# A change to a kernel

A Trainium2 kernel in Tile for eight cores. Each change is traced through the code before it is run; then its result is given, and at the end why.

## The inputs

From the reference program:

~~~python
kernel_name = 'mk_seq_postln_d1_jaxref_r4_ce4fcf'
_drawn_inputs = setup_float32
def setup_float32(seed: int=0):
    np.random.seed(seed)
    _w = jnp.asarray
    def _L0_attn_setup():
        import jax, jax.numpy as jnp
        import numpy as np
        B, N, D = (2, 512, 256)
        H, FD, HD = (16, 16, 64)
        ENC = 128
        EPS = 1e-12
        RD = 4.0
        RRD = 2.0
        R2 = float(np.sqrt(2.0))
        def taylor_exp(x):
            x2 = (x[..., :, None] * x[..., None, :]).reshape(*x.shape[:-1], FD * FD) / R2
            return jnp.concatenate([jnp.ones_like(x[..., :1]), x / RRD, x2 / RD], axis=-1)
        key = jax.random.key(0)
        ks = jax.random.split(key, 7)
        s = 1.0 / np.sqrt(D)
        x = jax.random.normal(ks[0], (B, N, D), dtype=jnp.float32)
        Wq = jax.random.normal(ks[1], (H * FD, D), dtype=jnp.float32) * s
        Wk = jax.random.normal(ks[2], (H * FD, D), dtype=jnp.float32) * s
        Wv = jax.random.normal(ks[3], (H * HD, D), dtype=jnp.float32) * s
        Wk_enc = jax.random.normal(ks[4], (H * FD, D), dtype=jnp.float32) * s
        Wv_enc = jax.random.normal(ks[5], (H * HD, D), dtype=jnp.float32) * s
        Wout = jax.random.normal(ks[6], (D, H * HD), dtype=jnp.float32) * s
        return {'x': x, 'Wq': Wq, 'Wk': Wk, 'Wv': Wv, 'Wk_enc': Wk_enc, 'Wv_enc': Wv_enc, 'Wout': Wout}
    _L0_attn_in = _L0_attn_setup()
    def _L0_ffn_setup():
        import jax, jax.numpy as jnp
        import numpy as np
        E, H, I = (8, 256, 1024)
        B, S = (4, 512)
        key = jax.random.key(0)
        k0, k1, k2, k3 = jax.random.split(key, 4)
        s = 0.02
        return {'hidden_states': jax.random.normal(k0, (B, S, H), dtype=jnp.float32), 'w1': jax.random.normal(k1, (E, H, I), dtype=jnp.float32) * s, 'b1': jnp.zeros((E, I), dtype=jnp.float32), 'w2': jax.random.normal(k2, (E, I, H), dtype=jnp.float32) * s, 'b2': jnp.zeros((E, H), dtype=jnp.float32), 'wr': jax.random.normal(k3, (H, E), dtype=jnp.float32) * s, 'br': jnp.zeros((E,), dtype=jnp.float32)}
    _L0_ffn_in = _L0_ffn_setup()
    _d = {'L0_attn_x': _L0_attn_in['x'], 'L0_attn_Wq': _L0_attn_in['Wq'], 'L0_attn_Wk': _L0_attn_in['Wk'], 'L0_attn_Wv': _L0_attn_in['Wv'], 'L0_attn_Wk_enc': _L0_attn_in['Wk_enc'], 'L0_attn_Wv_enc': _L0_attn_in['Wv_enc'], 'L0_attn_Wout': _L0_attn_in['Wout'], 'L0_ffn_w1': _L0_ffn_in['w1'], 'L0_ffn_b1': _L0_ffn_in['b1'], 'L0_ffn_w2': _L0_ffn_in['w2'], 'L0_ffn_b2': _L0_ffn_in['b2'], 'L0_ffn_wr': _L0_ffn_in['wr'], 'L0_ffn_br': _L0_ffn_in['br']}
    _x0 = _d['L0_attn_x']
    _d['L0_attn_x'] = jax.random.normal(jax.random.fold_in(jax.random.key(0), 1), (8, 512, 256), dtype=_x0.dtype)
    del _x0
    return _d
def setup_float32(seed=0):
    import zlib
    import numpy as np
    out = dict(_drawn_inputs(seed))
    spreads = {'L0_ffn_b1': (0.0, 0.409), 'L0_ffn_b2': (0.0, 0.1), 'L0_ffn_br': (0.0, 0.1)}
    factors = {}
    for name, (base, spread) in spreads.items():
        noise = np.random.default_rng([zlib.crc32(name.encode()), seed]).standard_normal(out[name].shape)
        drawn = base * np.exp(spread * noise) if base else spread * noise
        out[name] = jnp.asarray(drawn.astype(out[name].dtype))
    for name, factor in factors.items():
        out[name] = (out[name] * factor).astype(out[name].dtype)
    return out
def setup_inputs():
    return {k: jnp.asarray(v).astype(jnp.bfloat16) for k, v in setup_float32(0).items()}
~~~

## The kernel

This version passes the check below.

~~~python
from collections import deque
import concourse.bass as bass
from concourse import mybir
from concourse.masks import make_identity
from concourse.replica_groups import PhysicalAddress, get_dma_mask_from_physical, logical_to_physical_core_id
DT = mybir.dt
AF = mybir.ActivationFunctionType
ALU = mybir.AluOpType
BF = DT.bfloat16
F32 = DT.float32
AX = mybir.AxisListType
P = 128
NT = 4
D = 256
H = 16
HD = 64
E = 8
I = 1024
def input_shard_spec():
    return {"L0_attn_x": (("core_a", "core_b", "hbm"), None, None)}
def kernel(tc, ins, outs):
    nc = tc.nc
    out = outs[0]
    from contextlib import ExitStack
    with ExitStack() as st:
        cp = st.enter_context(tc.tile_pool(name="const", bufs=1))
        wk = st.enter_context(tc.tile_pool(name="work", bufs=2))
        ps = st.enter_context(tc.tile_pool(name="psum", bufs=2, space=bass.MemoryType.PSUM))
        body(tc, nc, ins, out, cp, wk, ps)
def body(tc, nc, ins, out, cp, wk, ps):
    V, S, G, T = nc.vector, nc.scalar, nc.gpsimd, nc.tensor
    x_d = ins["L0_attn_x"]
    g = lambda n: ins["L0_" + n][:]
    def ct(shape, dt, name):
        return cp.tile(shape, dt, name=name)
    uid = [0]
    def psS(dt=F32, shape=None):
        uid[0] += 1
        return ps.tile(shape or [P, 1024], dt, name=f"S{uid[0]}", tag="S", bufs=2)
    def psY(dt=F32, shape=None):
        uid[0] += 1
        return ps.tile(shape or [P, 512], dt, name=f"Y{uid[0]}", tag="Y", bufs=3)
    def psM(dt=F32, shape=None):
        uid[0] += 1
        return ps.tile(shape or [P, 512], dt, name=f"M{uid[0]}", tag="M", bufs=1)
    x_tok = ct([P, NT, D], BF, "x_tok")
    nc.sync.dma_start(out=x_tok[:], in_=x_d[0].rearrange("(t p) d -> p t d", p=P))
    stg = cp.tile([P, 8192], BF, name="stg", tag="stg")
    def sub(off, n, k):
        return stg[:, off:off + n * k].rearrange("p (n k) -> p n k", k=k)
    wq, wkk, wke = sub(0, 2, D), sub(512, 2, D), sub(1024, 2, D)
    wv, wve, wo = sub(1536, 8, D), sub(3584, 8, D), sub(5632, 2, 1024)
    for t_, n_ in ((wq, "attn_Wq"), (wkk, "attn_Wk"), (wke, "attn_Wk_enc")):
        nc.sync.dma_start(out=t_[:], in_=g(n_).rearrange("(t p) d -> p t d", p=P))
    nc.sync.dma_start(out=wve[:], in_=g("attn_Wv_enc").rearrange("(t p) d -> p t d", p=P))
    nc.sync.dma_start(out=wv[:], in_=g("attn_Wv").rearrange("(t p) d -> p t d", p=P))
    nc.sync.dma_start(out=wo[:], in_=g("attn_Wout").rearrange("(t p) d -> p t d", p=P))
    wr = ct([P, 2, E], BF, "wr")
    nc.sync.dma_start(out=wr[:], in_=g("ffn_wr").rearrange("(t p) e -> p t e", p=P))
    br_p = ct([P, E], BF, "br_p")
    G.memset(br_p[:], 0.0)
    nc.sync.dma_start(out=br_p[0:1, :], in_=g("ffn_br").rearrange("(o e) -> o e", o=1))
    b1_p = ct([P, I], BF, "b1_p")
    G.memset(b1_p[:], 0.0)
    nc.sync.dma_start(out=b1_p[0:E, :], in_=g("ffn_b1"))
    b2_p = ct([P, D], BF, "b2_p")
    G.memset(b2_p[:], 0.0)
    nc.sync.dma_start(out=b2_p[0:E, :], in_=g("ffn_b2"))
    w1 = [ct([P, 2, I], BF, f"w1_{e}") for e in range(E)]
    w2 = [ct([P, 8, D], BF, f"w2_{e}") for e in range(E)]
    for e in range(E):
        nc.sync.dma_start(out=w1[e][:], in_=g("ffn_w1")[e].rearrange("(k p) i -> p k i", p=P))
        nc.sync.dma_start(out=w2[e][:], in_=g("ffn_w2")[e].rearrange("(k p) d -> p k d", p=P))
    ident = ct([P, P], BF, "ident")
    make_identity(nc, ident[:])
    ones = ct([P, P], BF, "ones")
    V.memset(ones[:], 1.0)
    tri = ct([P, P], BF, "tri")
    G.affine_select(tri[:], ones[:], pattern=[[1, P]], compare_op=ALU.is_ge, fill=0.0, base=0, channel_multiplier=-1)
    tris = ct([P, P], BF, "tris")
    G.affine_select(tris[:], ones[:], pattern=[[1, P]], compare_op=ALU.is_ge, fill=0.0, base=-1, channel_multiplier=-1)
    hm = ct([P, 8], F32, "hm")
    V.memset(hm[:], 1.0)
    G.affine_select(hm[:], hm[:], pattern=[[-16, 8]], compare_op=ALU.is_ge, fill=0.0, base=0, channel_multiplier=1)
    G.affine_select(hm[:], hm[:], pattern=[[16, 8]], compare_op=ALU.is_ge, fill=0.0, base=15, channel_multiplier=-1)
    mhalf = ct([P, 1], F32, "mhalf")
    V.memset(mhalf[:], -0.5)
    iota_i = ct([P, 512], DT.int32, "iota_i")
    G.iota(iota_i[:], pattern=[[1, 512]], base=0, channel_multiplier=0)
    iota_h = ct([P, 512], DT.float16, "iota_h")
    V.tensor_copy(iota_h[:], iota_i[:])
    iota8 = ct([P, E], F32, "iota8")
    V.tensor_copy(iota8[:], iota_i[:, 0:E])
    cyc = [0]
    def evac(dst, src):
        cyc[0] += 1
        if cyc[0] % 2:
            V.tensor_copy(dst, src)
        else:
            S.copy(dst, src)
    xT = ct([P, 2, 512], BF, "xT")
    def trans(pairs, dst):
        t = psM(BF, [P, 1024]) if cyc[0] % 2 else psY(BF, [P, 1024])
        for i_, s_ in enumerate(pairs):
            T.transpose(t[:, i_ * P:(i_ + 1) * P], s_, ident[:])
        evac(dst, t[:, 0:len(pairs) * P].rearrange("p (a b) -> p a b", b=P))
    trans([x_tok[:, t, dk * P:(dk + 1) * P] for dk in range(2) for t in range(NT)],
          xT[:].rearrange("p a (t b) -> p (a t) b", b=P))
    wqT = ct([P, 2, D], BF, "wqT")
    wkT = ct([P, 2, D], BF, "wkT")
    wkeT = ct([P, 2, D], BF, "wkeT")
    for s_, d_ in ((wq, wqT), (wkk, wkT), (wke, wkeT)):
        trans([s_[:, t, dk * P:(dk + 1) * P] for dk in range(2) for t in range(2)],
              d_[:].rearrange("p a (t b) -> p (a t) b", b=P))
    qf = ct([P, 2, 512], BF, "qf")
    kT = ct([P, 2, 512], BF, "kT")
    keT = ct([P, 2, P], BF, "keT")
    qm = [wk.tile([P, 8, 512], BF, name=f"qm{t}", tag="big") for t in range(2)]
    for t in range(2):
        for w_, d_, n_ in ((wqT, qf, 512), (wkeT, keT, P), (wkT, kT, 512)):
            p_ = psY()
            for dk in range(2):
                T.matmul(p_[:, 0:n_], lhsT=w_[:, dk, t * P:(t + 1) * P], rhs=xT[:, dk, 0:n_], start=dk == 0, stop=dk == 1)
            evac(d_[:, t, :], p_[:, 0:n_])
        for h in range(8):
            V.tensor_scalar(qm[t][:, h, :], qf[:, t, :], hm[:, h:h + 1], None, ALU.mult)
    wvx = cp.tile([P, 2, 2, 1024], BF, name="wvx", tag="wvx")
    wvT, wveT = wvx[:, 0], wvx[:, 1]
    for s_, d_ in ((wve, wveT), (wv, wvT)):
        for dk in range(2):
            trans([s_[:, t, dk * P:(dk + 1) * P] for t in range(8)], d_[:, dk, :].rearrange("p (t b) -> p t b", b=P))
    vt = [ct([P, H, 65], BF, f"v{m}") for m in range(5)]
    vc = [vt[0]] + [ct([P, H, 65], BF, f"vc{m}") for m in range(1, 4)]
    for m in range(5):
        G.memset(vt[m][:, :, 64:65], 1.0)
        p_ = psS()
        w_ = wveT if m == 0 else wvT
        tt = 0 if m == 0 else m - 1
        for hf in range(2):
            for dk in range(2):
                T.matmul(p_[:, hf * 512:(hf + 1) * 512], lhsT=xT[:, dk, tt * P:(tt + 1) * P],
                         rhs=w_[:, dk, hf * 512:(hf + 1) * 512], start=dk == 0, stop=dk == 1)
        evac(vt[m][:, :, 0:64], p_[:].rearrange("p (h e) -> p h e", e=64))
        if 1 <= m <= 3:
            G.tensor_tensor(vc[m][:], vc[m - 1][:], vt[m][:], ALU.add)
    WO = ct([P, 8, 264], BF, "WO")
    IW = ct([P, 2, 264], BF, "IW")
    lc = ct([P, 2, E], F32, "lc")
    def wout_prep():
        for dk in range(2):
            trans([wo[:, dk, k * P:(k + 1) * P] for k in range(8)], WO[:, :, dk * P:(dk + 1) * P])
        p_ = psM()
        for k in range(8):
            for dk in range(2):
                T.matmul(p_[:, k * E:(k + 1) * E], lhsT=wo[:, dk, k * P:(k + 1) * P], rhs=wr[:, dk, :], start=dk == 0, stop=dk == 1)
        for dk in range(2):
            T.matmul(p_[:, 64:72], lhsT=ones[:], rhs=wr[:, dk, :], start=dk == 0, stop=dk == 1)
        T.matmul(p_[:, 72:80], lhsT=ones[:], rhs=br_p[:], start=True, stop=True)
        V.tensor_copy(WO[:, :, 256:264], p_[:, 0:64].rearrange("p (k e) -> p k e", e=E))
        V.tensor_copy(lc[:], p_[:, 64:80].rearrange("p (k e) -> p k e", e=E))
        G.memset(IW[:], 0.0)
        for dk in range(2):
            G.tensor_copy(IW[:, dk, dk * P:(dk + 1) * P], ident[:])
            G.tensor_copy(IW[:, dk, 256:264], wr[:, dk, :])
    b2T = ct([P, 2, E], F32, "b2T")
    def b2_prep():
        p_ = psM()
        for dk in range(2):
            T.matmul(p_[:, dk * E:(dk + 1) * E], lhsT=b2_p[:, dk * P:(dk + 1) * P], rhs=ident[:, 0:E], start=True, stop=True)
        V.tensor_copy(b2T[:], p_[:, 0:16].rearrange("p (k e) -> p k e", e=E))
    esel = cp.tile([P, E, 512], BF, name="esel", tag="wvx")
    V.tensor_copy(esel[:], ident[:, 0:E].unsqueeze(2).broadcast_to([P, E, 512]))
    wout_prep()
    b2_prep()
    yn = [wk.tile([P, 1024], BF, name=f"yn{j}", tag="yn", bufs=2) for j in range(NT)]
    x1 = ct([P, NT, D], F32, "x1")
    x1b = ct([P, NT, D], BF, "x1b")
    oh = ct([P, NT, 2, E], BF, "oh")
    gate = ct([P, NT], F32, "gate")
    dl = ct([P, NT], F32, "dl")
    fill = deque()
    Atiles = {}
    def do_fill(budget):
        while fill and budget > 0:
            c_, f_ = fill.popleft()
            f_()
            budget -= c_
    def score_unit(j, t, m):
        s_ = psS()
        k_ = keT[:, t, :] if m == 0 else kT[:, t, (m - 1) * P:m * P]
        for q_ in range(2):
            T.matmul(s_[:, q_ * 512:(q_ + 1) * 512], lhsT=k_, rhs=qm[t][:, 4 * q_:4 * q_ + 4, j * P:(j + 1) * P],
                     start=True, stop=True)
        uid[0] += 1
        a_ = wk.tile([P, 8, P], BF, name=f"A{uid[0]}", tag="A", bufs=14)
        S.activation(a_[:], s_[:].rearrange("p (h n) -> p h n", n=P), AF.Square, bias=1.0, scale=0.25)
        if m == j + 1:
            G.affine_select(a_[:], a_[:], pattern=[[0, 8], [1, P]], compare_op=ALU.is_ge, fill=0.0, base=0, channel_multiplier=-1)
        Atiles[(j, t, m)] = a_
    def av_group(j, t, half):
        y_ = psY()
        yv = y_[:, 0:260].rearrange("p (h e) -> p h e", e=65)
        h0 = t * 8 + half * 4
        def consts():
            T.matmul(y_[:, 0:260], lhsT=ones[:], rhs=vc[j][:, h0:h0 + 4, :], start=True, stop=False, skip_group_check=True)
            T.matmul(y_[:, 0:260], lhsT=tri[:], rhs=vt[j + 1][:, h0:h0 + 4, :], start=False, stop=False, skip_group_check=True)
        fill.append((230, consts))
        def head(i_):
            def f():
                for m in range(j + 2):
                    T.matmul(yv[:, i_, :], lhsT=Atiles[(j, t, m)][:, half * 4 + i_, :], rhs=vt[m][:, h0 + i_, :],
                             start=False, stop=m == j + 1, skip_group_check=True)
            return f
        for i_ in range(4):
            fill.append((30 * (j + 2), head(i_)))
        def norm():
            z_ = wk.tile([P, 4], F32, name=f"z{j}_{t}_{half}", tag="z", bufs=4)
            V.tensor_scalar(z_[:], yv[:, :, 64], 2e-12, None, ALU.add)
            V.reciprocal(z_[:], z_[:])
            V.tensor_tensor(yn[j][:, h0 * 64:(h0 + 4) * 64].rearrange("p (h e) -> p h e", e=64), yv[:, :, 0:64],
                            z_[:].unsqueeze(2).broadcast_to([P, 4, 64]), ALU.mult)
        fill.append((0, norm))
    def post(j):
        yT = wk.tile([P, 8, P], BF, name=f"yT{j}", tag="yT", bufs=2)
        def tr():
            t_ = psM(BF, [P, 1024])
            for k in range(8):
                T.transpose(t_[:, k * P:(k + 1) * P], yn[j][:, k * P:(k + 1) * P], ident[:])
            V.tensor_copy(yT[:], t_[:].rearrange("p (a b) -> p a b", b=P))
        fill.append((450, tr))
        def proj():
            r_ = psM()
            for dk in range(2):
                T.matmul(r_[:, 0:264], lhsT=xT[:, dk, j * P:(j + 1) * P], rhs=IW[:, dk, :], start=dk == 0, stop=False)
            for k in range(8):
                T.matmul(r_[:, 0:264], lhsT=yT[:, k, :], rhs=WO[:, k, :], start=False, stop=k == 7)
            st_ = wk.tile([P, 6], F32, name=f"st{j}", tag="st", bufs=2)
            mv = wk.tile([P, 2], F32, name=f"mv{j}", tag="mv", bufs=2)
            rs = wk.tile([P, 1], F32, name=f"rs{j}", tag="rs", bufs=2)
            V.bn_stats(st_[:], r_[:, 0:256])
            V.bn_aggr(mv[:], st_[:])
            V.tensor_scalar(rs[:], mv[:, 1:2], 1e-5, None, ALU.add)
            G.tensor_tensor(rs[:], rs[:], mhalf[:], ALU.pow)
            lg = wk.tile([P, E], F32, name=f"lg{j}", tag="lg", bufs=2)
            l2 = wk.tile([P, E], F32, name=f"l2{j}", tag="l2", bufs=2)
            V.tensor_scalar(l2[:], lc[:, 0, :], mv[:, 0:1], None, ALU.mult)
            V.tensor_tensor(lg[:], r_[:, 256:264], l2[:], ALU.subtract)
            V.tensor_scalar(x1[:, j, :], r_[:, 0:256], mv[:, 0:1], rs[:, 0:1], ALU.subtract, ALU.mult)
            V.scalar_tensor_tensor(lg[:], lg[:], rs[:, 0:1], lc[:, 1, :], ALU.mult, ALU.add)
            G.tensor_copy(x1b[:, j, :], x1[:, j, :])
            mx = wk.tile([P, 8], F32, name=f"mx{j}", tag="mx", bufs=2)
            mi = wk.tile([P, 8], DT.uint32, name=f"mi{j}", tag="mi", bufs=2)
            ef = wk.tile([P, 1], F32, name=f"ef{j}", tag="ef", bufs=2)
            V.max(mx[:], lg[:])
            V.max_index(mi[:], mx[:], lg[:])
            V.tensor_copy(ef[:], mi[:, 0:1])
            V.tensor_scalar(oh[:, j, 0, :], iota8[:], ef[:, 0:1], None, ALU.is_equal)
            V.tensor_scalar(oh[:, j, 1, :], iota8[:], ef[:, 0:1], None, ALU.is_gt)
            V.tensor_tensor(dl[:, j:j + 1], mx[:, 0:1], mx[:, 1:2], ALU.subtract)
        fill.append((1100, proj))
    for j in range(NT):
        for t in range(2):
            for m in range(j + 2):
                score_unit(j, t, m)
                do_fill(500)
            for half in range(2):
                av_group(j, t, half)
        post(j)
    do_fill(1e9)
    gt = ct([P, NT], F32, "gt")
    S.activation(gt[:], dl[:], AF.Tanh, scale=0.5)
    V.tensor_scalar(gate[:], gt[:], 0.5, 0.5, ALU.mult, ALU.add)
    rk = psY()
    cn = psM()
    for j in range(NT):
        T.matmul(cn[:, 0:16], lhsT=ones[:], rhs=oh[:, j, :, :], start=j == 0, stop=j == NT - 1)
    for j in range(NT):
        seq = [(ones, jj, 0) for jj in range(j)] + [(tris, j, 0)] + [(ones, jj, 1) for jj in range(NT)]
        for i_, (l_, jj, w_) in enumerate(seq):
            T.matmul(rk[:, j * E:(j + 1) * E], lhsT=l_[:], rhs=oh[:, jj, w_, :], start=i_ == 0, stop=i_ == len(seq) - 1)
    meta = ct([1, 16], DT.int32, "meta")
    V.tensor_scalar(meta[:, 0:8], cn[0:1, 0:8], 1.0, None, ALU.max)
    V.tensor_copy(meta[:, 8:16], cn[0:1, 8:16])
    sl8 = ct([P, NT, E], F32, "sl8")
    slot = ct([P, NT], F32, "slot")
    V.tensor_tensor(sl8[:], oh[:, :, 0, :], rk[:, 0:32].rearrange("p (j e) -> p j e", e=E), ALU.mult)
    V.tensor_reduce(slot[:], sl8[:], AX.X, ALU.add)
    def at(shape, name):
        return wk.tile(shape, BF, name=name, tag="A", bufs=14)
    pm2 = [at([P, 2, 512], f"Pm{j}") for j in range(2)]
    Pm = [pm2[j // 2][:, j % 2] for j in range(NT)]
    for j in range(NT):
        V.tensor_scalar(Pm[j], iota_h[:], slot[:, j:j + 1], None, ALU.is_equal)
    def getregs(eng, n, lo, hi, off):
        regs = [eng.alloc_register(f"{eng.engine}_{off}_{i_}".replace(".", "_")) for i_ in range(n)]
        eng.load(regs, meta[0:1, off:off + n])
        return [eng.snap(r_, min_val=lo, max_val=hi) for r_ in regs]
    c_pe = getregs(T, 8, 1, 512, 0)
    c_act = getregs(S, 8, 1, 512, 0)
    c_dve = getregs(V, 8, 1, 512, 0)
    o_dve = getregs(V, 8, 0, 512, 8)
    xs = [at([P, 1024], f"xs{k}") for k in range(2)]
    for k in range(2):
        G.memset(xs[k][:, 512:1024], 0.0)
    for dk in range(2):
        p_ = psY()
        for j in range(NT):
            T.matmul(p_[:], lhsT=x1b[:, j, dk * P:(dk + 1) * P], rhs=Pm[j], start=j == 0, stop=j == NT - 1)
        if dk == 0:
            V.tensor_copy(xs[dk][:, 0:512], p_[:])
        else:
            S.copy(xs[dk][:, 0:512], p_[:])
    pt2 = [at([P, 2, 512], f"PT{s}") for s in range(2)]
    PT = [pt2[s // 2][:, s % 2] for s in range(NT)]
    ysT = [at([P, 1024], f"ysT{k}") for k in range(2)]
    def pt_build(s):
        t_ = psM(BF, [P, 1024])
        for j in range(NT):
            T.transpose(t_[:, j * P:(j + 1) * P], Pm[j][:, s * P:(s + 1) * P], ident[:])
        V.tensor_copy(PT[s], t_[:, 0:512])
    hts = {}
    yes = [ct([P, 2, 512], BF, f"ye{i_}") for i_ in range(2)]
    for y_ in yes:
        G.memset(y_[:], 0.0)
    def up(e):
        sh = T.shape_register(0)
        T.move_shape([sh], [[(1, c_pe[e])]])
        sa = S.shape_register(0)
        S.move_shape([sa], [[(1, c_act[e]), (512, 2)]])
        xe = wk.tile([P, 2, 512], BF, name=f"xe{e}", tag="xe", bufs=2)
        for k in range(2):
            V.tensor_copy(xe[:, k, :], xs[k][:, bass.ds(o_dve[e], 512)])
        ht = wk.tile([P, 8, 512], BF, name=f"ht{e}", tag="big", bufs=2)
        hts[e] = ht
        for mp in range(4):
            s_ = psS(F32, [P, 2, 512])
            for mm in range(2):
                m = mp * 2 + mm
                o_ = s_[:, mm, :].shape_from_register(sh)
                T.matmul(o_, lhsT=b1_p[:, m * P:(m + 1) * P], rhs=esel[:, e, :].shape_from_register(sh), start=True, stop=False)
                for k in range(2):
                    T.matmul(o_, lhsT=w1[e][:, k, m * P:(m + 1) * P], rhs=xe[:, k, :].shape_from_register(sh), start=False, stop=k == 1)
            S.activation(ht[:, 2 * mp:2 * mp + 2, :].shape_from_register(sa), s_[:].shape_from_register(sa), AF.Gelu)
    def down(e):
        sh = T.shape_register(1)
        T.move_shape([sh], [[(1, c_pe[e])]])
        sv = V.shape_register(0)
        V.move_shape([sv], [[(1, c_dve[e])]])
        ye = yes[e % 2]
        for m2 in range(2):
            p_ = psY()
            for k in range(8):
                T.matmul(p_[:].shape_from_register(sh), lhsT=w2[e][:, k, m2 * P:(m2 + 1) * P],
                         rhs=hts[e][:, k, :].shape_from_register(sh), start=k == 0, stop=k == 7)
            V.tensor_scalar(ye[:, m2, :].shape_from_register(sv), p_[:].shape_from_register(sv), b2T[:, m2, e:e + 1], None, ALU.add)
            V.tensor_copy(ysT[m2][:, bass.ds(o_dve[e], 512)], ye[:, m2, :])
    for e in range(E):
        up(e)
        if e < NT:
            pt_build(e)
        if e:
            down(e - 1)
    down(E - 1)
    ys = at([P, NT, D], "ys")
    for s in range(NT):
        t_ = psY(BF, [P, 1024])
        for dk in range(2):
            T.transpose(t_[:, dk * P:(dk + 1) * P], ysT[dk][:, s * P:(s + 1) * P], ident[:])
        V.tensor_copy(ys[:, s, :], t_[:, 0:256])
    mine = at([P, NT, D], "mine")
    every = cp.tile([P, 8, NT, D], BF, name="every", tag="stg")
    G.memset(every[:], 0.0)
    for j in range(NT):
        p_ = psY()
        for s in range(NT):
            T.matmul(p_[:, 0:256], lhsT=PT[s][:, j * P:(j + 1) * P], rhs=ys[:, s, :], start=s == 0, stop=s == NT - 1)
        x2 = wk.tile([P, D], F32, name=f"x2{j}", tag="x2", bufs=2)
        V.scalar_tensor_tensor(x2[:], p_[:, 0:256], gate[:, j:j + 1], x1[:, j, :], ALU.mult, ALU.add)
        st_ = wk.tile([P, 6], F32, name=f"st2{j}", tag="st", bufs=2)
        mv = wk.tile([P, 2], F32, name=f"mv2{j}", tag="mv", bufs=2)
        rs = wk.tile([P, 1], F32, name=f"rs2{j}", tag="rs", bufs=2)
        V.bn_stats(st_[:], x2[:])
        V.bn_aggr(mv[:], st_[:])
        V.tensor_scalar(rs[:], mv[:, 1:2], 1e-5, None, ALU.add)
        G.tensor_tensor(rs[:], rs[:], mhalf[:], ALU.pow)
        V.tensor_scalar(mine[:, j, :], x2[:], mv[:, 0:1], rs[:, 0:1], ALU.subtract, ALU.mult)
    gather(tc, nc, out, mine, every)
def gather(tc, nc, out, mine, every):
    def engines(src, dst):
        mask = get_dma_mask_from_physical(src, dst)
        return mask, bin(mask).count("1")
    with tc.collective(replica_groups=[list(range(8))], shared_outs=[every[:]], sems=NT) as cc:
        for arm in tc.SwitchCoreId([mybir.EngineType.Pool]):
            rank = arm.logical % 8
            base = arm.logical - rank
            phys = [logical_to_physical_core_id(base + r, arm.node_id_4) for r in range(8)]
            root = PhysicalAddress.from_phys(phys[0], node_id=arm.node_id_4)
            if not rank:
                cc.wait_entry_barrier(synchronizes=[])
            for j in range(NT):
                if rank:
                    cc.remote_dma(every[:, rank, j, :], mine[:, j, :], remote_sem=cc.sems[j], pid=root.pnc,
                                  routing_id=root.rid, dma_engine_mask=engines(phys[rank], phys[0])[0])
                else:
                    cc.wait_inc(cc.sems[j], sum(engines(phys[r], phys[0])[1] for r in range(1, 8)),
                                acquire=[every[:, 1:8, j, :]])
    for j in range(NT):
        nc.scalar.dma_start(out=out[0, j * P:(j + 1) * P, :], in_=mine[:, j, :])
        nc.sync.dma_start(out=out[1:8, j * P:(j + 1) * P, :].rearrange("r p d -> p r d"), in_=every[:, 1:8, j, :])
~~~

## The check

Each version is built for the chip and then run in the instruction-level simulator with its race detector on. The run must end, and the outputs must be finite and agree with the reference within bounds. A version can fail by a data race, a semaphore race, a deadlock, NaN or inf, wrong values, a read of memory that it has not written, or a refusal by the build. The simulator fills memory that was never written with NaN and refuses most reads of bytes that still belong to an earlier tile. Tile gives a tile its slot at its first write; tiles of one tag take their slots in the order in which the code first writes them, while other ready work may be reordered; a deadlock over slots is found when the kernel is built.

## Change 1, to the kernel above

~~~diff
--- before.py
+++ after.py
@@ -43,29 +43,37 @@
     def psM(dt=F32, shape=None):
         uid[0] += 1
         return ps.tile(shape or [P, 512], dt, name=f"M{uid[0]}", tag="M", bufs=1)
-    x_tok = ct([P, NT, D], BF, "x_tok")
-    nc.sync.dma_start(out=x_tok[:], in_=x_d[0].rearrange("(t p) d -> p t d", p=P))
-    stg = cp.tile([P, 8192], BF, name="stg", tag="stg")
-    def sub(off, n, k):
-        return stg[:, off:off + n * k].rearrange("p (n k) -> p n k", k=k)
-    wq, wkk, wke = sub(0, 2, D), sub(512, 2, D), sub(1024, 2, D)
-    wv, wve, wo = sub(1536, 8, D), sub(3584, 8, D), sub(5632, 2, 1024)
-    for t_, n_ in ((wq, "attn_Wq"), (wkk, "attn_Wk"), (wke, "attn_Wk_enc")):
-        nc.sync.dma_start(out=t_[:], in_=g(n_).rearrange("(t p) d -> p t d", p=P))
-    nc.sync.dma_start(out=wve[:], in_=g("attn_Wv_enc").rearrange("(t p) d -> p t d", p=P))
-    nc.sync.dma_start(out=wv[:], in_=g("attn_Wv").rearrange("(t p) d -> p t d", p=P))
+    warm = ct([P, 512], BF, "warm")
+    wsc = ct([P, 8], F32, "wsc")
+    def keep_warm(n, w=512):
+        p_ = psY()
+        for _ in range(n):
+            T.matmul(p_[:, 0:w], lhsT=warm[:, 0:P], rhs=warm[:, 0:w], start=True, stop=True, skip_group_check=True)
+    V.memset(warm[:], 0.0)
+    S.activation(wsc[:], warm[:, 0:8], AF.Gelu)
+    xT = ct([P, 2, 512], BF, "xT")
+    wqT = ct([P, 2, D], BF, "wqT")
+    wkT = ct([P, 2, D], BF, "wkT")
+    wkeT = ct([P, 2, D], BF, "wkeT")
+    wvT = ct([P, 2, 1024], BF, "wvT")
+    wveT = ct([P, 2, 1024], BF, "wveT")
+    WO = ct([P, 8, 272], BF, "WO")
+    for d_, s_ in ((xT, x_d[0]), (wqT, g("attn_Wq")), (wkT, g("attn_Wk")), (wkeT, g("attn_Wk_enc")),
+                   (wveT, g("attn_Wv_enc")), (wvT, g("attn_Wv")), (WO[:, :, 0:256], g("attn_Wout"))):
+        nc.sync.dma_start_transpose(out=d_[:, :, :], in_=s_)
+    wo = ct([P, 2, 1024], BF, "wo")
     nc.sync.dma_start(out=wo[:], in_=g("attn_Wout").rearrange("(t p) d -> p t d", p=P))
     wr = ct([P, 2, E], BF, "wr")
-    nc.sync.dma_start(out=wr[:], in_=g("ffn_wr").rearrange("(t p) e -> p t e", p=P))
+    nc.gpsimd.dma_start(out=wr[:], in_=g("ffn_wr").rearrange("(t p) e -> p t e", p=P))
     br_p = ct([P, E], BF, "br_p")
     G.memset(br_p[:], 0.0)
-    nc.sync.dma_start(out=br_p[0:1, :], in_=g("ffn_br").rearrange("(o e) -> o e", o=1))
+    nc.gpsimd.dma_start(out=br_p[0:1, :], in_=g("ffn_br").rearrange("(o e) -> o e", o=1))
     b1_p = ct([P, I], BF, "b1_p")
     G.memset(b1_p[:], 0.0)
-    nc.sync.dma_start(out=b1_p[0:E, :], in_=g("ffn_b1"))
-    b2_p = ct([P, D], BF, "b2_p")
-    G.memset(b2_p[:], 0.0)
-    nc.sync.dma_start(out=b2_p[0:E, :], in_=g("ffn_b2"))
+    nc.gpsimd.dma_start(out=b1_p[0:E, :], in_=g("ffn_b1"))
+    b2_r = ct([P, E, D], BF, "b2_r")
+    G.memset(b2_r[:], 0.0)
+    nc.gpsimd.dma_start(out=b2_r[0:1, :, :], in_=g("ffn_b2").rearrange("(o e) d -> o e d", o=1))
     w1 = [ct([P, 2, I], BF, f"w1_{e}") for e in range(E)]
     w2 = [ct([P, 8, D], BF, f"w2_{e}") for e in range(E)]
     for e in range(E):
@@ -73,12 +81,12 @@
         nc.sync.dma_start(out=w2[e][:], in_=g("ffn_w2")[e].rearrange("(k p) d -> p k d", p=P))
     ident = ct([P, P], BF, "ident")
     make_identity(nc, ident[:])
-    ones = ct([P, P], BF, "ones")
+    ones = ct([P, 512], BF, "ones")
     V.memset(ones[:], 1.0)
     tri = ct([P, P], BF, "tri")
-    G.affine_select(tri[:], ones[:], pattern=[[1, P]], compare_op=ALU.is_ge, fill=0.0, base=0, channel_multiplier=-1)
+    G.affine_select(tri[:], ones[:, 0:P], pattern=[[1, P]], compare_op=ALU.is_ge, fill=0.0, base=0, channel_multiplier=-1)
     tris = ct([P, P], BF, "tris")
-    G.affine_select(tris[:], ones[:], pattern=[[1, P]], compare_op=ALU.is_ge, fill=0.0, base=-1, channel_multiplier=-1)
+    G.affine_select(tris[:], ones[:, 0:P], pattern=[[1, P]], compare_op=ALU.is_ge, fill=0.0, base=-1, channel_multiplier=-1)
     hm = ct([P, 8], F32, "hm")
     V.memset(hm[:], 1.0)
     G.affine_select(hm[:], hm[:], pattern=[[-16, 8]], compare_op=ALU.is_ge, fill=0.0, base=0, channel_multiplier=1)
@@ -88,7 +96,7 @@
     iota_i = ct([P, 512], DT.int32, "iota_i")
     G.iota(iota_i[:], pattern=[[1, 512]], base=0, channel_multiplier=0)
     iota_h = ct([P, 512], DT.float16, "iota_h")
-    V.tensor_copy(iota_h[:], iota_i[:])
+    V.tensor_scalar(iota_h[:], iota_i[:], 1.0, None, ALU.add)
     iota8 = ct([P, E], F32, "iota8")
     V.tensor_copy(iota8[:], iota_i[:, 0:E])
     cyc = [0]
@@ -98,20 +106,7 @@
             V.tensor_copy(dst, src)
         else:
             S.copy(dst, src)
-    xT = ct([P, 2, 512], BF, "xT")
-    def trans(pairs, dst):
-        t = psM(BF, [P, 1024]) if cyc[0] % 2 else psY(BF, [P, 1024])
-        for i_, s_ in enumerate(pairs):
-            T.transpose(t[:, i_ * P:(i_ + 1) * P], s_, ident[:])
-        evac(dst, t[:, 0:len(pairs) * P].rearrange("p (a b) -> p a b", b=P))
-    trans([x_tok[:, t, dk * P:(dk + 1) * P] for dk in range(2) for t in range(NT)],
-          xT[:].rearrange("p a (t b) -> p (a t) b", b=P))
-    wqT = ct([P, 2, D], BF, "wqT")
-    wkT = ct([P, 2, D], BF, "wkT")
-    wkeT = ct([P, 2, D], BF, "wkeT")
-    for s_, d_ in ((wq, wqT), (wkk, wkT), (wke, wkeT)):
-        trans([s_[:, t, dk * P:(dk + 1) * P] for dk in range(2) for t in range(2)],
-              d_[:].rearrange("p a (t b) -> p (a t) b", b=P))
+    keep_warm(7)
     qf = ct([P, 2, 512], BF, "qf")
     kT = ct([P, 2, 512], BF, "kT")
     keT = ct([P, 2, P], BF, "keT")
@@ -124,11 +119,6 @@
             evac(d_[:, t, :], p_[:, 0:n_])
         for h in range(8):
             V.tensor_scalar(qm[t][:, h, :], qf[:, t, :], hm[:, h:h + 1], None, ALU.mult)
-    wvx = cp.tile([P, 2, 2, 1024], BF, name="wvx", tag="wvx")
-    wvT, wveT = wvx[:, 0], wvx[:, 1]
-    for s_, d_ in ((wve, wveT), (wv, wvT)):
-        for dk in range(2):
-            trans([s_[:, t, dk * P:(dk + 1) * P] for t in range(8)], d_[:, dk, :].rearrange("p (t b) -> p t b", b=P))
     vt = [ct([P, H, 65], BF, f"v{m}") for m in range(5)]
     vc = [vt[0]] + [ct([P, H, 65], BF, f"vc{m}") for m in range(1, 4)]
     for m in range(5):
@@ -143,41 +133,36 @@
         evac(vt[m][:, :, 0:64], p_[:].rearrange("p (h e) -> p h e", e=64))
         if 1 <= m <= 3:
             G.tensor_tensor(vc[m][:], vc[m - 1][:], vt[m][:], ALU.add)
-    WO = ct([P, 8, 264], BF, "WO")
     IW = ct([P, 2, 264], BF, "IW")
     lc = ct([P, 2, E], F32, "lc")
     def wout_prep():
-        for dk in range(2):
-            trans([wo[:, dk, k * P:(k + 1) * P] for k in range(8)], WO[:, :, dk * P:(dk + 1) * P])
         p_ = psM()
         for k in range(8):
             for dk in range(2):
                 T.matmul(p_[:, k * E:(k + 1) * E], lhsT=wo[:, dk, k * P:(k + 1) * P], rhs=wr[:, dk, :], start=dk == 0, stop=dk == 1)
         for dk in range(2):
-            T.matmul(p_[:, 64:72], lhsT=ones[:], rhs=wr[:, dk, :], start=dk == 0, stop=dk == 1)
-        T.matmul(p_[:, 72:80], lhsT=ones[:], rhs=br_p[:], start=True, stop=True)
+            T.matmul(p_[:, 64:72], lhsT=ones[:, 0:P], rhs=wr[:, dk, :], start=dk == 0, stop=dk == 1)
+        T.matmul(p_[:, 72:80], lhsT=ones[:, 0:P], rhs=br_p[:], start=True, stop=True)
         V.tensor_copy(WO[:, :, 256:264], p_[:, 0:64].rearrange("p (k e) -> p k e", e=E))
         V.tensor_copy(lc[:], p_[:, 64:80].rearrange("p (k e) -> p k e", e=E))
         G.memset(IW[:], 0.0)
         for dk in range(2):
             G.tensor_copy(IW[:, dk, dk * P:(dk + 1) * P], ident[:])
             G.tensor_copy(IW[:, dk, 256:264], wr[:, dk, :])
-    b2T = ct([P, 2, E], F32, "b2T")
-    def b2_prep():
+    b1T = ct([P, 8, E], F32, "b1T")
+    def b1_prep():
         p_ = psM()
-        for dk in range(2):
-            T.matmul(p_[:, dk * E:(dk + 1) * E], lhsT=b2_p[:, dk * P:(dk + 1) * P], rhs=ident[:, 0:E], start=True, stop=True)
-        V.tensor_copy(b2T[:], p_[:, 0:16].rearrange("p (k e) -> p k e", e=E))
-    esel = cp.tile([P, E, 512], BF, name="esel", tag="wvx")
-    V.tensor_copy(esel[:], ident[:, 0:E].unsqueeze(2).broadcast_to([P, E, 512]))
-    wout_prep()
-    b2_prep()
+        for m in range(8):
+            T.matmul(p_[:, m * E:(m + 1) * E], lhsT=b1_p[:, m * P:(m + 1) * P], rhs=ident[:, 0:E], start=True, stop=True)
+        V.tensor_copy(b1T[:], p_[:, 0:64].rearrange("p (k e) -> p k e", e=E))
+    ADD1 = (0, 1)
     yn = [wk.tile([P, 1024], BF, name=f"yn{j}", tag="yn", bufs=2) for j in range(NT)]
     x1 = ct([P, NT, D], F32, "x1")
     x1b = ct([P, NT, D], BF, "x1b")
     oh = ct([P, NT, 2, E], BF, "oh")
     gate = ct([P, NT], F32, "gate")
     dl = ct([P, NT], F32, "dl")
+    ORDER = (1, 2, 3, 0)
     fill = deque()
     Atiles = {}
     def do_fill(budget):
@@ -194,6 +179,8 @@
         uid[0] += 1
         a_ = wk.tile([P, 8, P], BF, name=f"A{uid[0]}", tag="A", bufs=14)
         S.activation(a_[:], s_[:].rearrange("p (h n) -> p h n", n=P), AF.Square, bias=1.0, scale=0.25)
+        if j in ADD1:
+            V.tensor_scalar(a_[:], a_[:], 1.0, None, ALU.add)
         if m == j + 1:
             G.affine_select(a_[:], a_[:], pattern=[[0, 8], [1, P]], compare_op=ALU.is_ge, fill=0.0, base=0, channel_multiplier=-1)
         Atiles[(j, t, m)] = a_
@@ -202,14 +189,15 @@
         yv = y_[:, 0:260].rearrange("p (h e) -> p h e", e=65)
         h0 = t * 8 + half * 4
         def consts():
-            T.matmul(y_[:, 0:260], lhsT=ones[:], rhs=vc[j][:, h0:h0 + 4, :], start=True, stop=False, skip_group_check=True)
+            T.matmul(y_[:, 0:260], lhsT=ones[:, 0:P], rhs=vc[j][:, h0:h0 + 4, :], start=True, stop=False, skip_group_check=True)
             T.matmul(y_[:, 0:260], lhsT=tri[:], rhs=vt[j + 1][:, h0:h0 + 4, :], start=False, stop=False, skip_group_check=True)
-        fill.append((230, consts))
+        if j not in ADD1:
+            fill.append((230, consts))
         def head(i_):
             def f():
                 for m in range(j + 2):
                     T.matmul(yv[:, i_, :], lhsT=Atiles[(j, t, m)][:, half * 4 + i_, :], rhs=vt[m][:, h0 + i_, :],
-                             start=False, stop=m == j + 1, skip_group_check=True)
+                             start=j in ADD1 and m == 0, stop=m == j + 1, skip_group_check=True)
             return f
         for i_ in range(4):
             fill.append((30 * (j + 2), head(i_)))
@@ -233,21 +221,18 @@
             for dk in range(2):
                 T.matmul(r_[:, 0:264], lhsT=xT[:, dk, j * P:(j + 1) * P], rhs=IW[:, dk, :], start=dk == 0, stop=False)
             for k in range(8):
-                T.matmul(r_[:, 0:264], lhsT=yT[:, k, :], rhs=WO[:, k, :], start=False, stop=k == 7)
+                T.matmul(r_[:, 0:264], lhsT=yT[:, k, :], rhs=WO[:, k, 0:264], start=False, stop=k == 7)
             st_ = wk.tile([P, 6], F32, name=f"st{j}", tag="st", bufs=2)
             mv = wk.tile([P, 2], F32, name=f"mv{j}", tag="mv", bufs=2)
             rs = wk.tile([P, 1], F32, name=f"rs{j}", tag="rs", bufs=2)
             V.bn_stats(st_[:], r_[:, 0:256])
             V.bn_aggr(mv[:], st_[:])
-            V.tensor_scalar(rs[:], mv[:, 1:2], 1e-5, None, ALU.add)
-            G.tensor_tensor(rs[:], rs[:], mhalf[:], ALU.pow)
+            G.scalar_tensor_tensor(rs[:], mv[:, 1:2], 1e-5, mhalf[:], ALU.add, ALU.pow)
             lg = wk.tile([P, E], F32, name=f"lg{j}", tag="lg", bufs=2)
             l2 = wk.tile([P, E], F32, name=f"l2{j}", tag="l2", bufs=2)
             V.tensor_scalar(l2[:], lc[:, 0, :], mv[:, 0:1], None, ALU.mult)
             V.tensor_tensor(lg[:], r_[:, 256:264], l2[:], ALU.subtract)
-            V.tensor_scalar(x1[:, j, :], r_[:, 0:256], mv[:, 0:1], rs[:, 0:1], ALU.subtract, ALU.mult)
             V.scalar_tensor_tensor(lg[:], lg[:], rs[:, 0:1], lc[:, 1, :], ALU.mult, ALU.add)
-            G.tensor_copy(x1b[:, j, :], x1[:, j, :])
             mx = wk.tile([P, 8], F32, name=f"mx{j}", tag="mx", bufs=2)
             mi = wk.tile([P, 8], DT.uint32, name=f"mi{j}", tag="mi", bufs=2)
             ef = wk.tile([P, 1], F32, name=f"ef{j}", tag="ef", bufs=2)
@@ -256,9 +241,11 @@
             V.tensor_copy(ef[:], mi[:, 0:1])
             V.tensor_scalar(oh[:, j, 0, :], iota8[:], ef[:, 0:1], None, ALU.is_equal)
             V.tensor_scalar(oh[:, j, 1, :], iota8[:], ef[:, 0:1], None, ALU.is_gt)
+            V.tensor_scalar(x1b[:, j, :], r_[:, 0:256], mv[:, 0:1], rs[:, 0:1], ALU.subtract, ALU.mult)
+            V.tensor_scalar(x1[:, j, :], r_[:, 0:256], mv[:, 0:1], rs[:, 0:1], ALU.subtract, ALU.mult)
             V.tensor_tensor(dl[:, j:j + 1], mx[:, 0:1], mx[:, 1:2], ALU.subtract)
         fill.append((1100, proj))
-    for j in range(NT):
+    for j in ORDER:
         for t in range(2):
             for m in range(j + 2):
                 score_unit(j, t, m)
@@ -266,98 +253,125 @@
             for half in range(2):
                 av_group(j, t, half)
         post(j)
+        if j == 1:
+            wout_prep()
+            b1_prep()
     do_fill(1e9)
-    gt = ct([P, NT], F32, "gt")
-    S.activation(gt[:], dl[:], AF.Tanh, scale=0.5)
-    V.tensor_scalar(gate[:], gt[:], 0.5, 0.5, ALU.mult, ALU.add)
+    keep_warm(8)
     rk = psY()
     cn = psM()
-    for j in range(NT):
-        T.matmul(cn[:, 0:16], lhsT=ones[:], rhs=oh[:, j, :, :], start=j == 0, stop=j == NT - 1)
-    for j in range(NT):
-        seq = [(ones, jj, 0) for jj in range(j)] + [(tris, j, 0)] + [(ones, jj, 1) for jj in range(NT)]
-        for i_, (l_, jj, w_) in enumerate(seq):
-            T.matmul(rk[:, j * E:(j + 1) * E], lhsT=l_[:], rhs=oh[:, jj, w_, :], start=i_ == 0, stop=i_ == len(seq) - 1)
+    z32 = warm[:, 0:32]
+    T.matmul(rk[:, 0:32], lhsT=ones[:, 0:P], rhs=z32, start=True, stop=False, skip_group_check=True)
+    for jj in range(NT):
+        j = ORDER[jj]
+        T.matmul(cn[:, 0:16], lhsT=ones[:, 0:P], rhs=oh[:, j, :, :], start=jj == 0, stop=jj == NT - 1)
+        T.matmul(rk[:, j * E:(j + 1) * E], lhsT=tris[:], rhs=oh[:, j, 0, :], start=False, stop=False, skip_group_check=True)
+        for k in range(jj + 1, NT):
+            T.matmul(rk[:, ORDER[k] * E:(ORDER[k] + 1) * E], lhsT=ones[:, 0:P], rhs=oh[:, j, 0, :], start=False,
+                     stop=jj == NT - 1, skip_group_check=True)
     meta = ct([1, 16], DT.int32, "meta")
+    cnf = ct([P, 8], F32, "cnf")
+    val = ct([P, NT, E], F32, "val")
     V.tensor_scalar(meta[:, 0:8], cn[0:1, 0:8], 1.0, None, ALU.max)
+    V.scalar_tensor_tensor(val[:], rk[:, 0:32].rearrange("p (j e) -> p j e", e=E), 1.0, oh[:, :, 0, :], ALU.add, ALU.mult)
     V.tensor_copy(meta[:, 8:16], cn[0:1, 8:16])
+    V.tensor_copy(cnf[:], cn[:, 8:16])
+    def setup(eng, specs):
+        r = [eng.alloc_register(f"cnt{i_}_{str(eng.engine)[-4:]}") for i_ in range(E)]
+        eng.load(r, meta[0:1, 0:E])
+        c = [eng.snap(x_, min_val=1, max_val=512) for x_ in r]
+        regs = [eng.alloc_register(f"cst{i_}_{str(eng.engine)[-4:]}") for i_ in range(3)]
+        for r_, v_ in zip(regs, (1, 512, 2)):
+            eng.reg_mov(r_, v_)
+        one, w_, two = (eng.snap(r_, min_val=v_, max_val=v_) for r_, v_ in zip(regs, (1, 512, 2)))
+        out_ = []
+        for si, second in enumerate(specs):
+            d2 = (w_, two) if second else (one, one)
+            sh = [eng.shape_register(si * E + e) for e in range(E)]
+            for h_ in range(2):
+                eng.move_shape(sh[4 * h_:4 * h_ + 4], [[(one, c[4 * h_ + e]), d2, (one, one), (one, one)] for e in range(4)])
+            out_.append(sh)
+        return out_
+    (sh_pe,) = setup(T, [False])
+    sh_v1, sh_v2 = setup(V, [False, True])
+    (sh_a,) = setup(S, [False])
+    ro = [V.alloc_register(f"off{i_}") for i_ in range(E)]
+    V.load(ro, meta[0:1, E:2 * E])
+    o_dve = [V.snap(x_, min_val=0, max_val=512) for x_ in ro]
+    def at(shape, name):
+        return wk.tile(shape, BF, name=name, tag="A", bufs=14)
+    keep_warm(4)
+    xes, hts = {}, {}
+    pt2 = [at([P, 2, 512], f"PT{s}") for s in range(2)]
+    PT = [pt2[s // 2][:, s % 2] for s in range(NT)]
+    ysT = ct([P, 2, 1024], BF, "ysT")
+    yes = [at([P, 2, 512], f"ye{i_}") for i_ in range(2)]
+    pm2 = [at([P, 2, 512], f"Pm{j}") for j in range(2)]
+    Pm = [pm2[j // 2][:, j % 2] for j in range(NT)]
+    for y_ in yes:
+        G.memset(y_[:], 0.0)
     sl8 = ct([P, NT, E], F32, "sl8")
     slot = ct([P, NT], F32, "slot")
-    V.tensor_tensor(sl8[:], oh[:, :, 0, :], rk[:, 0:32].rearrange("p (j e) -> p j e", e=E), ALU.mult)
-    V.tensor_reduce(slot[:], sl8[:], AX.X, ALU.add)
-    def at(shape, name):
-        return wk.tile(shape, BF, name=name, tag="A", bufs=14)
-    pm2 = [at([P, 2, 512], f"Pm{j}") for j in range(2)]
-    Pm = [pm2[j // 2][:, j % 2] for j in range(NT)]
-    for j in range(NT):
-        V.tensor_scalar(Pm[j], iota_h[:], slot[:, j:j + 1], None, ALU.is_equal)
-    def getregs(eng, n, lo, hi, off):
-        regs = [eng.alloc_register(f"{eng.engine}_{off}_{i_}".replace(".", "_")) for i_ in range(n)]
-        eng.load(regs, meta[0:1, off:off + n])
-        return [eng.snap(r_, min_val=lo, max_val=hi) for r_ in regs]
-    c_pe = getregs(T, 8, 1, 512, 0)
-    c_act = getregs(S, 8, 1, 512, 0)
-    c_dve = getregs(V, 8, 1, 512, 0)
-    o_dve = getregs(V, 8, 0, 512, 8)
-    xs = [at([P, 1024], f"xs{k}") for k in range(2)]
-    for k in range(2):
-        G.memset(xs[k][:, 512:1024], 0.0)
-    for dk in range(2):
-        p_ = psY()
+    gt = ct([P, NT], F32, "gt")
+    def disp(e):
+        pe_ = wk.tile([P, NT, 512], BF, name=f"pe{e}", tag="pe", bufs=2)
+        s_ = psS(F32, [P, 2, 512])
         for j in range(NT):
-            T.matmul(p_[:], lhsT=x1b[:, j, dk * P:(dk + 1) * P], rhs=Pm[j], start=j == 0, stop=j == NT - 1)
-        if dk == 0:
-            V.tensor_copy(xs[dk][:, 0:512], p_[:])
-        else:
-            S.copy(xs[dk][:, 0:512], p_[:])
-    pt2 = [at([P, 2, 512], f"PT{s}") for s in range(2)]
-    PT = [pt2[s // 2][:, s % 2] for s in range(NT)]
-    ysT = [at([P, 1024], f"ysT{k}") for k in range(2)]
-    def pt_build(s):
-        t_ = psM(BF, [P, 1024])
-        for j in range(NT):
-            T.transpose(t_[:, j * P:(j + 1) * P], Pm[j][:, s * P:(s + 1) * P], ident[:])
-        V.tensor_copy(PT[s], t_[:, 0:512])
-    hts = {}
-    yes = [ct([P, 2, 512], BF, f"ye{i_}") for i_ in range(2)]
-    for y_ in yes:
-        G.memset(y_[:], 0.0)
+            V.tensor_scalar(pe_[:, j, :].shape_from_register(sh_v1[e]), iota_h[:].shape_from_register(sh_v1[e]),
+                            val[:, j, e:e + 1], None, ALU.is_equal)
+        for k in range(2):
+            for j in range(NT):
+                T.matmul(s_[:, k, :].shape_from_register(sh_pe[e]), lhsT=x1b[:, j, k * P:(k + 1) * P],
+                         rhs=pe_[:, j, :].shape_from_register(sh_pe[e]), start=j == 0, stop=j == NT - 1)
+        xe = wk.tile([P, 2, 512], BF, name=f"xe{e}", tag="xe", bufs=2)
+        V.tensor_copy(xe[:].shape_from_register(sh_v2[e]), s_[:].shape_from_register(sh_v2[e]))
+        xes[e] = xe
     def up(e):
-        sh = T.shape_register(0)
-        T.move_shape([sh], [[(1, c_pe[e])]])
-        sa = S.shape_register(0)
-        S.move_shape([sa], [[(1, c_act[e]), (512, 2)]])
-        xe = wk.tile([P, 2, 512], BF, name=f"xe{e}", tag="xe", bufs=2)
-        for k in range(2):
-            V.tensor_copy(xe[:, k, :], xs[k][:, bass.ds(o_dve[e], 512)])
         ht = wk.tile([P, 8, 512], BF, name=f"ht{e}", tag="big", bufs=2)
         hts[e] = ht
         for mp in range(4):
             s_ = psS(F32, [P, 2, 512])
             for mm in range(2):
                 m = mp * 2 + mm
-                o_ = s_[:, mm, :].shape_from_register(sh)
-                T.matmul(o_, lhsT=b1_p[:, m * P:(m + 1) * P], rhs=esel[:, e, :].shape_from_register(sh), start=True, stop=False)
+                o_ = s_[:, mm, :]
                 for k in range(2):
-                    T.matmul(o_, lhsT=w1[e][:, k, m * P:(m + 1) * P], rhs=xe[:, k, :].shape_from_register(sh), start=False, stop=k == 1)
-            S.activation(ht[:, 2 * mp:2 * mp + 2, :].shape_from_register(sa), s_[:].shape_from_register(sa), AF.Gelu)
+                    T.matmul(o_.shape_from_register(sh_pe[e]), lhsT=w1[e][:, k, m * P:(m + 1) * P],
+                             rhs=xes[e][:, k, :].shape_from_register(sh_pe[e]), start=k == 0, stop=k == 1)
+                S.activation(ht[:, m, :].shape_from_register(sh_a[e]), o_.shape_from_register(sh_a[e]), AF.Gelu,
+                             bias=b1T[:, m, e:e + 1])
     def down(e):
-        sh = T.shape_register(1)
-        T.move_shape([sh], [[(1, c_pe[e])]])
-        sv = V.shape_register(0)
-        V.move_shape([sv], [[(1, c_dve[e])]])
         ye = yes[e % 2]
         for m2 in range(2):
             p_ = psY()
+            o_ = p_[:].shape_from_register(sh_pe[e])
+            T.matmul(o_, lhsT=b2_r[:, e, m2 * P:(m2 + 1) * P], rhs=ones[:].shape_from_register(sh_pe[e]), start=True, stop=False)
             for k in range(8):
-                T.matmul(p_[:].shape_from_register(sh), lhsT=w2[e][:, k, m2 * P:(m2 + 1) * P],
-                         rhs=hts[e][:, k, :].shape_from_register(sh), start=k == 0, stop=k == 7)
-            V.tensor_scalar(ye[:, m2, :].shape_from_register(sv), p_[:].shape_from_register(sv), b2T[:, m2, e:e + 1], None, ALU.add)
-            V.tensor_copy(ysT[m2][:, bass.ds(o_dve[e], 512)], ye[:, m2, :])
+                T.matmul(o_, lhsT=w2[e][:, k, m2 * P:(m2 + 1) * P], rhs=hts[e][:, k, :].shape_from_register(sh_pe[e]),
+                         start=False, stop=k == 7)
+            V.tensor_copy(ye[:, m2, :].shape_from_register(sh_v1[e]), p_[:].shape_from_register(sh_v1[e]))
+        V.tensor_copy(ysT[:, :, bass.ds(o_dve[e], 512)], ye[:])
+    def slots():
+        V.tensor_tensor(sl8[:], oh[:, :, 0, :], cnf[:].unsqueeze(1).broadcast_to([P, NT, E]), ALU.mult)
+        V.tensor_tensor(sl8[:], sl8[:], val[:], ALU.add)
+        V.tensor_reduce(slot[:], sl8[:], AX.X, ALU.add)
+        for j in range(NT):
+            V.tensor_scalar(Pm[j], iota_h[:], slot[:, j:j + 1], None, ALU.is_equal)
+        S.activation(gt[:], dl[:], AF.Tanh, scale=0.5)
+        V.tensor_scalar(gate[:], gt[:], 0.5, 0.5, ALU.mult, ALU.add)
+    def pt_build(s):
+        t_ = psM(BF, [P, 1024])
+        for j in range(NT):
+            T.transpose(t_[:, j * P:(j + 1) * P], Pm[j][:, s * P:(s + 1) * P], ident[:])
+        V.tensor_copy(PT[s], t_[:, 0:512])
+    disp(0)
     for e in range(E):
         up(e)
-        if e < NT:
-            pt_build(e)
+        if e + 1 < E:
+            disp(e + 1)
+        if e == 1:
+            slots()
+        if 2 <= e < 2 + NT:
+            pt_build(e - 2)
         if e:
             down(e - 1)
     down(E - 1)
@@ -365,10 +379,10 @@
     for s in range(NT):
         t_ = psY(BF, [P, 1024])
         for dk in range(2):
-            T.transpose(t_[:, dk * P:(dk + 1) * P], ysT[dk][:, s * P:(s + 1) * P], ident[:])
+            T.transpose(t_[:, dk * P:(dk + 1) * P], ysT[:, dk, s * P:(s + 1) * P], ident[:])
         V.tensor_copy(ys[:, s, :], t_[:, 0:256])
     mine = at([P, NT, D], "mine")
-    every = cp.tile([P, 8, NT, D], BF, name="every", tag="stg")
+    every = ct([P, 8, NT, D], BF, "every")
     G.memset(every[:], 0.0)
     for j in range(NT):
         p_ = psY()
@@ -381,8 +395,7 @@
         rs = wk.tile([P, 1], F32, name=f"rs2{j}", tag="rs", bufs=2)
         V.bn_stats(st_[:], x2[:])
         V.bn_aggr(mv[:], st_[:])
-        V.tensor_scalar(rs[:], mv[:, 1:2], 1e-5, None, ALU.add)
-        G.tensor_tensor(rs[:], rs[:], mhalf[:], ALU.pow)
+        G.scalar_tensor_tensor(rs[:], mv[:, 1:2], 1e-5, mhalf[:], ALU.add, ALU.pow)
         V.tensor_scalar(mine[:, j, :], x2[:], mv[:, 0:1], rs[:, 0:1], ALU.subtract, ALU.mult)
     gather(tc, nc, out, mine, every)
 def gather(tc, nc, out, mine, every):
~~~

### Trace

1. The hunks in order:
 - The loads of `x_tok` and `stg` go. `warm`, `wsc`, `keep_warm` and seven crossbar transposes on the sync queue into `xT`, `wqT`, `wkT`, `wkeT`, `wveT`, `wvT`, `WO` come. `wo` gets its own tile, small loads move to gpsimd, and `b2_p` becomes `b2_r`.
 - `ones` grows to 512 columns and `iota_h` becomes 1..512.
 - The PE transposes and `wvx` go, with `esel` and `b2T`. `b1T` comes, written by `b1_prep`.
 - Blocks 0 and 1 add 1 to `a_` in place of `consts`, and the block order becomes `(1, 2, 3, 0)`.
 - `rs` comes from one gpsimd instruction, and `x1b` straight from PSUM.
 - `rk` is summed in the new order. `cnf` and `val` come, with 8 shape registers on T and S and 16 on V.
 - `xs` goes. `disp` builds `pe` (new tag, 2 buffers) and `xe`.
 - `up` and `down` change their bias. `ysT` leaves tag `A` and becomes a constant; `yes` moves into `A`.
 - `every` leaves tag `stg` for its own slot.

2. Transposed loads. `x_d[0]` is [512, 256] and `xT` is [128, 2, 512], so `xT[p, k, n] = x[n, k*128+p]`, the layout the matmuls read. `wvT` from [1024, 256] is alike. `WO[:, :, 0:256]` from [256, 1024] gives `WO[p, k, d]`. Its row of 272 elements is 544 bytes, 17 times 32, so every block stays 32-byte aligned as the Trainium skill's DMA page asks. Is a second transposing stream in flight? All seven sit on one queue and each core's sends of `mine` come at the end, behind data that depends on them. No.

3. Does block 1's projection read `WO` columns 256:264 or `IW` before they are written? `post(1)` only appends `proj`; `wout_prep()` is traced before the next `score_unit` and its `do_fill`. The writers come first in the trace.

4. Accumulation with `start=j in ADD1 and m == 0`. For j=1, head 0 runs m=0 (start), 1, 2, then head 1 starts in the same bank. By the PSUM page of the Trainium skill that start clears bits and not data, and head 0 is already complete. Columns 65 to 129 are overwritten from a clear bit. For j=2 and 3 `consts` is still appended and starts the bank. Adding 1 before `affine_select` leaves masked entries at 0, which equals the old `ones` and `tri` sum.

5. Slots of tag `A` (14). Block 1 needs 3+3 and its first half-pair costs 720, drained in two fills. Block 2 needs 4+4; each pair costs 1420 against four fills. In block 3, t=0, the queue of 2970 goes as 590, 590, 690, 1100, so block 2's last four tiles are read by the third unit. t=1 makes five tiles beside five, so about 10 are live. Block 0 adds three beside five. The later users are `PT` 2, `ye` 2, `Pm` 2, `ys` and `mine`, eight in all. No cycle appears.

6. Ranks. The zero matmul starts `rk[:, 0:32]`. At jj=0 j=1, `tris` adds block 1 and `ones` adds it to blocks 2, 3, 0. At jj=3 j=0 only `tris` runs. `val` is (rank+1) times the one-hot, so tokens off the expert hold 0, and `iota_h` starts at 1, so none match. `slot = cnf + rank + 1` meets the same iota. fp16 holds integers up to 512 exactly.

7. Experts. `disp` writes c columns of `pe_`, `xe` and `s_`, and `up` and `down` read the same c. Does the 512-column copy of `ye` meet unwritten bytes? `G.memset(y_[:], 0.0)` covers it. Offsets reach 512, and `ysT` has 1024 columns; expert 0 fills 0:512 and later ones overwrite their tails in order.

8. Is there still room? Removed: `x_tok` 2048, `stg` 16384, `wvx` 8192, `b2_p` 512. Added or widened tiles look larger, so the bytes per partition are added up.
 - `warm` 1024, `xT` 2048, three small weights 3072, `wvT` and `wveT` 8192, `WO` 4352, `wo` 4096: 22784.
 - `b1_p` 2048, `b2_r` 4096, `w1` and `w2` 65536: 94464.
 - `ident` 256, `ones` 1024, `tri` and `tris` 512, `iota_i` 2048, `iota_h` 1024: 99328.
 - `qf` 2048, `kT` 2048, `keT` 512, five `v` and three `vc` at 2080 = 16640: 120576.
 - `IW` 1056, `b1T` 256, `x1` 4096, `x1b` 2048, `ysT` 4096, `every` 16384: 148512.
 - Small tiles (`wsc`, `wr`, `hm`, `lc`, `oh`, `val`, `sl8` and others): about 750, so about 149260.

9. Work pool: `big` 2×8192 = 16384, `yn` 4096, `A` 14×2048 = 28672, `yT` 4096, `x2` 2048, `pe` 2×4096 = 8192, `xe` 4096: 67584. The statistics tags, at 32 bytes a slot, add about 640: 68224.
 The total is about 217480 bytes.

10. The limit. The Trainium skill's SBUF page gives 224 KiB less 16 KiB of descriptor scratch, which is 208 KiB, or 212992 bytes. Without any small tile the sum is 148512 + 67584 = 216096, already more than 3,000 over. Can tiles share? Each constant has its own name and so its own tag; without `offset=`, only equal tags share slots, and `every` no longer shares `stg`. The old version by the same count takes about 201400 and fits.

11. PSUM: `S` 2×2 banks, `Y` 3, `M` 1, eight in all, unchanged. The new gpsimd operands `mv`, `mhalf`, `rs` are in SBUF. The Trainium skill does not say how many shape registers an engine has.

12. Weighing: data flow, ranks and slots close. The total of steps 8 to 10 exceeds the usable partition on every schedule and would be met first, at slot layout. The forecast is a refusal for space; the doubt is whether the builder's limit is exactly 208 KiB.

Verdict before the run: the build refuses it (chance of passing: 27 in 100).

### Result

The version was refused by the build.

~~~text
ValueError: I-485: Engine Pool is invalid for TensorScalarPtr instruction. Must be DVE. A scalar_tensor_tensor runs only on the Vector engine (DVE), and the compiler refuses the program. Use nc.vector.scalar_tensor_tensor
~~~

## Trying a fix

The message refuses a `scalar_tensor_tensor` on the Pool engine, which it names TensorScalarPtr and allows only on DVE. The change sets it off with `G.scalar_tensor_tensor(rs[:], mv[:, 1:2], 1e-5, mhalf[:], ALU.add, ALU.pow)`. That line stands twice: in `proj` and in the last loop before `gather`. No other `scalar_tensor_tensor` is issued on `G`. The operands are in SBUF, as step 11 says, but the engine is wrong for the instruction itself. A repair has to supply (variance + 1e-5) to the power -0.5 through instructions that their engines accept. The printed passing kernel does so with `V.tensor_scalar` for the add and `G.tensor_tensor` for the power. Moving the fused form to `V` would be shorter, but no printed line runs `ALU.pow` there, so the proven pair is taken at both places.

~~~diff
--- before.py
+++ after.py
@@ -228,5 +228,6 @@
             V.bn_stats(st_[:], r_[:, 0:256])
             V.bn_aggr(mv[:], st_[:])
-            G.scalar_tensor_tensor(rs[:], mv[:, 1:2], 1e-5, mhalf[:], ALU.add, ALU.pow)
+            V.tensor_scalar(rs[:], mv[:, 1:2], 1e-5, None, ALU.add)
+            G.tensor_tensor(rs[:], rs[:], mhalf[:], ALU.pow)
             lg = wk.tile([P, E], F32, name=f"lg{j}", tag="lg", bufs=2)
             l2 = wk.tile([P, E], F32, name=f"l2{j}", tag="l2", bufs=2)
@@ -396,5 +397,6 @@
         V.bn_stats(st_[:], x2[:])
         V.bn_aggr(mv[:], st_[:])
-        G.scalar_tensor_tensor(rs[:], mv[:, 1:2], 1e-5, mhalf[:], ALU.add, ALU.pow)
+        V.tensor_scalar(rs[:], mv[:, 1:2], 1e-5, None, ALU.add)
+        G.tensor_tensor(rs[:], rs[:], mhalf[:], ALU.pow)
         V.tensor_scalar(mine[:, j, :], x2[:], mv[:, 0:1], rs[:, 0:1], ALU.subtract, ALU.mult)
     gather(tc, nc, out, mine, every)
~~~

Both pairs of instructions stood in the passing kernel with the same operands, so the refusal over the engine must go. They add no tile and no slot. The open risk is the space of steps 8 to 10: 216096 bytes without the small tiles, against about 208 KiB usable. The patch does not alter that sum, and the first refusal may have come before slots were laid out. A second refusal, for space, is more likely than a pass. Chance of passing: 32 in 100.

The patched version was refused by the build.

~~~text
ValueError: Not enough space for pool "work" with 66.625 kb per partition, max_allocated=0 in MemoryType.SB. There was 61.96875 kb per partition left
Pool allocated at kernel.py:27
~~~

### A second try, on top of the first

The refusal over the engine is gone, and a second fault that it hid now shows: space, which steps 8 to 10 found. Pool `work` needs 66.625 kb, which is step 9's 68224 bytes. The message leaves it 61.96875 kb, or 63456 bytes, so 4768 are missing. With about 208 KiB usable, that puts pool `const` at about 149,400 bytes, near step 8's 149260. The change took `every` (16384 bytes) out of tag `stg` and gave `wvT` and `wveT` a slot of 4096 each. A repair has to free 4768 bytes. `wvT` and `wveT` are last read by the matmuls that fill `vt`, long before `every` is first written. Both as one tile `wvx` in tag `stg`, shared with `every`, free 8192 bytes. Sharing `ysT` with `wvT` would free 4096, too few.

~~~diff
--- before.py
+++ after.py
@@ -56,6 +56,6 @@
     wkT = ct([P, 2, D], BF, "wkT")
     wkeT = ct([P, 2, D], BF, "wkeT")
-    wvT = ct([P, 2, 1024], BF, "wvT")
-    wveT = ct([P, 2, 1024], BF, "wveT")
+    wvx = cp.tile([P, 2, 2, 1024], BF, name="wvx", tag="stg")
+    wvT, wveT = wvx[:, 0], wvx[:, 1]
     WO = ct([P, 8, 272], BF, "WO")
     for d_, s_ in ((xT, x_d[0]), (wqT, g("attn_Wq")), (wkT, g("attn_Wk")), (wkeT, g("attn_Wk_enc")),
@@ -384,5 +384,5 @@
         V.tensor_copy(ys[:, s, :], t_[:, 0:256])
     mine = at([P, NT, D], "mine")
-    every = ct([P, 8, NT, D], BF, "every")
+    every = cp.tile([P, 8, NT, D], BF, name="every", tag="stg")
     G.memset(every[:], 0.0)
     for j in range(NT):
~~~

The constants fall by 8192 bytes, which leaves 71648 for `work`, against the 68224 it needs. The slot of `stg` stays 16384 bytes, the size of `every`. The memset of `every` now waits for the last matmul that reads `wvx`; nothing before that matmul needs `every`, so no cycle arises. Each view starts on a multiple of 32 bytes for the transposes. What remains open is the shape registers, slots of tag `A` and numerical agreement, none of which has been run. Chance of passing: 71 in 100.

The patched version passed the check.

The run confirms the second patch: both refusals are gone and all outputs agree with the reference within bounds, in the simulator, since the patched version was not run on a chip. Together the patches cure both faults for the check. They give up the fused gpsimd instruction for `rs` at two places and the separate slots of `wvT`, `wveT` and `every`, whose memset now waits for the last reader of `wvx`.

## Why change 1 failed

Two rules decide the case. The first is the engine rule, and it comes from the message: a `scalar_tensor_tensor` runs only on the Vector engine. Before the change these lines kept to it, because the add ran on `V` and gpsimd ran only a `tensor_tensor`. The message does not say which of the two fused lines it met; both broke the rule.

The second rule is room: the pools together must fit the usable partition, 208 KiB by the Trainium skill's SBUF page, and equal tags share slots. The kernel before the change kept its largest early tile, `stg`, in the slot that `every` took later. The change gives `every` a slot of its own, and with the other new tiles the pools no longer fit.

On a chip. The build refuses this version, so no program exists and nothing reaches a chip.

The trace in hindsight. The forecast of a refusal was right, but the first refusal was for an engine. Step 11 passed the faulty line with "The new gpsimd operands `mv`, `mhalf`, `rs` are in SBUF", which is true but tests memory only, not whether Pool may run the instruction. Step 12 is false in "would be met first"; the engine check was. Steps 8 to 10 hold: once the engine fault was gone the build refused the version for space, and step 9's work pool of 68224 bytes is exact. The builder's numbers fit a limit of about 208 KiB.

To carry over. When a change fuses two instructions into one on gpsimd, check that this engine may run the fused instruction, not only that its operands lie in SBUF; a `scalar_tensor_tensor` belongs on the Vector engine. Where a count of bytes also exceeds the partition, mending the first refusal does not remove the second.
